# Three-layer graph attention network with edge features over 440 edge slots

A Trainium2 kernel in raw Bass, and a series of changes to it. Each change is traced through the code, then its result is given.

The kernel runs three graph attention layers with 4, 1 and 8 heads; each layer walks `K = 40` batches of `B = 11` edge slots. SP writes the projected rows to a DRAM table, and the Pool queue gathers source rows into `rows`. VectorE, ScalarE and GpSimd share the weighting of rows by `OWNER`. For each slot TensorE multiplies `onehot` with `rows` into a `sum_bank`, and VectorE's `add` accumulates the bank into the slot's block of `sums`, whose number comes from a register row filled from `blk`. The counting semaphores in `ev`, raised by `done` and awaited by `need`, order the engines, each offset by `SEED`.

## The inputs

The reference program's inputs, by name, type and shape:

~~~text
x: float32 [3125, 256]
src: int32 [53125]
dst: int32 [53125]
edge_attr_3: float32 [53125, 3]
L0_gnn_W1: float32 [256, 256]
L0_gnn_a_src1: float32 [4, 64]
L0_gnn_a_dst1: float32 [4, 64]
L0_gnn_b1: float32 [256]
L0_gnn_W2: float32 [256, 256]
L0_gnn_a_src2: float32 [1, 256]
L0_gnn_a_dst2: float32 [1, 256]
L0_gnn_b2: float32 [256]
L1_gnn_W: float32 [256, 256]
L1_gnn_a_src: float32 [8, 32]
L1_gnn_a_dst: float32 [8, 32]
L1_gnn_edge_W: float32 [256, 3]
L1_gnn_edge_b: float32 [256]
L1_gnn_bias: float32 [256]
~~~

## The kernel

This version passes the check below. Parts that the changes do not touch are left out, as marked.

~~~python
from contextlib import ExitStack
import concourse.bass as bass
from concourse import mybir
F32 = mybir.dt.float32
I32 = mybir.dt.int32
BF16 = mybir.dt.bfloat16
ALU = mybir.AluOpType
ACT = mybir.ActivationFunctionType
AX = mybir.AxisListType
P = 128
N = 3125
D = 256
E = 53125
BLOCKS = -(-N // P)
FULL = N // P
REST = N - FULL * P
TILES = -(-E // P)
SLOTS = TILES + BLOCKS - 1
B = 11
K = SLOTS // B
BPAD = 12
Q = SLOTS // 4
BIG = 1.0e30
RING = 3
EPS = 1e-5
SLOPE = 0.2
SEED = 4
GATHERS = ((0, 4), (4, 8), (8, B))
FACES = ((0, 2), (2, 4), (4, 6), (6, 8), (8, 10), (10, B))
G = len(FACES)
assert SLOTS == B * K and SLOTS == 4 * Q and Q <= P
HEADS = (4, 1, 8)
CH = tuple(D // h for h in HEADS)
COLS = (CH[0] + 2, CH[1] + 2, CH[2] + 1)
VALS = tuple(h * c for h, c in zip(HEADS, COLS))
ROW = tuple(v + h for v, h in zip(VALS, HEADS))
VMAX, RMAX = max(VALS), max(ROW)
SELF = (True, True, False)
META = tuple(h + 3 for h in HEADS)
EARLY = (1, 1, 4)
HOTS = ((0, 6), (6, B))
OWNER = ("VAVVAVAVVVV", "VAAAAAAAAAA", "AVAPVPPVPPA")
OWN = tuple({e: tuple(s for s in range(B) if o[s] == e) for e in "VAP"} for o in OWNER)
LEAD = (2, 2, 2)
TROW = 4
XPART = 4
PAIRS = (BLOCKS + 1) // 2
WORK = 6
PEN_F, PEN_B, PEN_L, PEN_R, START = range(5)
AT = (
    dict(tops2=1, links=3, finish=5, mask=6, scores=7, tops=10, hot=4, load=5,
         link=5, exp=7, weights=8, hotT=(3, 4), copy=8,
         endsT=2, cols=4, weightsT=7, hotP=(1, 2), adst=6, scoresT=9),
    dict(tops2=0, links=1, finish=5, mask=6, scores=7, tops=10, hot=3, load=8,
         link=2, exp=7, weights=7, hotT=(0, 1), copy=7,
         endsT=1, cols=4, weightsT=7, hotP=(0, 1), adst=5, scoresT=8),
    dict(tops2=0, links=2, finish=5, mask=10, scores=8, tops=10, hot=6, load=4,
         link=3, exp=6, weights=8, hotT=(2, 5), copy=9,
         endsT=1, cols=4, weightsT=7, hotP=(1, 4), adst=3, scoresT=9),
)
def faces(k):
    if k == 0:
        late = ((6, 0), (7, 1), (8, 2), (9, 3), (10, 4), (10, 5))
        return [(i, 2, i) for i in range(G)] + [(p, 3, i) for p, i in late]
    return [(p, k + 3, i) for i, p in enumerate((0, 2, 4, 6, 8, 9))] if k + 3 < K else []
class Batch:
    def __init__(self, j, u):
        self.j, self.u = (j + u // RING), u % RING
        self.k = self.j * RING + self.u
    def after(self, n):
        return Batch(self.j, self.u + n)
def gat_kernel(nc, x, src, dst, edge_attr, w1, as1, ad1, b1, w2, as2, ad2, b2, w3, as3, ad3, edge_w, edge_b, b3, out):
    ctx = ExitStack()
    with ctx:
        def sb(name, shape, dt=F32):
            return ctx.enter_context(nc.sbuf_tensor(name, shape, dt))
        def dram(name, shape, dt=F32):
            return nc.dram_tensor(name, shape, dt, kind="Internal").ap()
        def sem(name):
            return ctx.enter_context(nc.semaphore(name))
# ... lines 81 to 156 left out
        def part(at, n, p=Q):
            return late[0:p, at:at + n]
# ... lines 159 to 187 left out
        bank = [ctx.enter_context(nc.psum_tensor(f"bank{i}", [P, 512], F32)) for i in range(8)]
        ps_hot, ps_T, ps_e = bank[0], bank[1], bank[2]
        ps_hotb = [[bank[i][:, :].bitcast(BF16) for i in two] for two in ((0, 7), (0, 7), (0, 0))]
        AD, WT, QT, FAC = 0, 264, 352, 440
# ... lines 192 to 232 left out
        s_out = sem("s_out")
        def need(eng, name, count):
            if isinstance(count, int) and count <= 0:
                return
            eng.wait_ge(ev[name], count + SEED)
        def need_apart(eng, *waits):
            for w, c in waits:
                if isinstance(w, str):
                    need(eng, w, c)
                else:
                    eng.wait_ge(w, c)
                if not isinstance(c, int):
                    eng.sem_inc(s_passed[eng], 1)
        def seeded(eng, which):
            for n in which.split():
                eng.sem_inc(ev[n], SEED)
        def done(inst, name):
            return inst.then_inc(ev[name], 1)
        def in_step(*steps):
            for i in range(-BLOCKS, 2 * BLOCKS):
                for body, ahead in steps:
                    if 0 <= i + ahead < BLOCKS:
                        body(i + ahead)
        twos = [range(j, min(j + 2, BLOCKS)) for j in range(0, BLOCKS, 2)]
        def table_written(eng, l):
            for u in range(TROW):
                eng.wait_ge(s_tab[l][u], 16 * len(range(u, BLOCKS, TROW)))
        def weighted(eng, l, k, s):
            e = OWNER[l][s]
            before = sum(K * len(OWN[i][e]) for i in range(l))
            need(eng, {"V": "mulv", "A": "mula", "P": "mulp"}[e],
                 before + k * len(OWN[l][e]) + OWN[l][e].index(s) + 1)
        def sum_bank(l, t, s):
            return ps_sum[l][(t.k * B + s) % len(ps_sum[l])]
        def batches(eng, body):
            for k in range(K):
                body(Batch(k // RING, k % RING), K - k)
        def block_regs(eng, tag):
            return [[eng.alloc_register(f"{tag}{u}_{i}") for i in range(B)] for u in range(RING)]
        MARKS = {}
        block = ctx.enter_context(nc.Block())
        @block.vector
        def _(dve):
            s_passed[dve] = sem("s_passed_dve")
            v = nc.vector
            seeded(dve, "hot sc1 sc2 sc3 sc top0 topf top ends0 ends1 ends2 runl runr rnew rdrop seg1 seg diff mask "
                        "resc mulv add prod dot tad biased h3 selfq selfz selfr e5 e6 e7 e8 sum stat aggr rst shf norm")
            regs = block_regs(dve, "blk_dve")
            step = [0]
            def ch(inst):
                step[0] += 1
                inst.then_inc(p_dve, 1)
                dve.wait_ge(p_dve, step[0])
                return step[0]
            def mark(name):
                MARKS[name] = step[0]
            def ones_cols(l):
                H, V, C = HEADS[l], COLS[l], CH[l]
                for u in range(TROW):
                    ch(v.memset(trow[:, u, 0:H * V].rearrange("p (h c) -> p h c", h=H)[:, :, C:V], 1.0))
            ones_cols(0)
            mark("ONES_DONE")
            def products(l):
                H = HEADS[l]
# ... lines 297 to 418 left out
            for l in range(3):
                H, C, V, VV = HEADS[l], CH[l], COLS[l], VALS[l]
# ... lines 421 to 436 left out
                def heads(t):
                    return t.rearrange("p (h c) -> p h c", h=HEADS[0])
# ... lines 439 to 450 left out
                def elu(b):
                    need(dve, "ex", b + 1)
                    need(dve, "yTp", BLOCKS + b - 2)
                    done(v.scalar_tensor_tensor(yin[:, b % 3, :], expo[:, b % 3, :], -1.0, work2[:, b % 4, :],
                                                ALU.add, ALU.max), "e8")
                def residual(b):
                    need(dve, "self2", b + 1)
                    done(v.scalar_tensor_tensor(nodes[:, b, :], work[:, b % WORK, 0:D], qz[:, 2, b, 0:1],
                                                nodes[:, b, :], ALU.mult, ALU.add), "sum")
                def normalise(b):
                    done(v.tensor_scalar(nodes[:, b, :], nodes[:, b, :], meanvar[:, b, 0:1], rstd[:, b:b + 1],
                                         ALU.subtract, ALU.mult), "norm")
                def split3(b):
                    need(dve, "h2", b + 1)
                    done(v.tensor_tensor(hnode3[:, b, 2, :], hdiff[:, b % 3, :], hnode3[:, b, 1, :], ALU.subtract), "h3")
# ... lines 466 to 508 left out
                def hot(t, l=l):
# ... lines 510 to 515 left out
                    done(v.tensor_scalar(onehotT[:, t.u, :], locb[:, t.u, :], pidx[:, :], None, ALU.is_equal), "hot")
                def scores(t, l=l, H=H, VV=VV):
                    kk = l * K + t.k
                    n = 2 * H if SELF[l] else H
                    sc = score[:, 0, 0:H * B].rearrange("p (h s) -> p s h", h=H)
                    ad = adsum[:, 0:n * B].rearrange("p (s n) -> p s n", s=B)
                    need(dve, "scT", kk)
                    need(dve, "ad", kk + 1)
                    need(dve, "w", kk)
                    done(v.tensor_reduce(ad, ps_e[:, AD:AD + 24 * B].rearrange("p (s i n) -> p s n i", s=B, i=3)[:, :, 0:n, :],
                                         AX.X, ALU.add), "sc1")
                    need(dve, "sc1", kk + 1)
                    dve.wait_ge(s_rows[l][t.u], (t.j + 1) * (16 * B))
                    if SELF[l]:
                        done(v.tensor_copy(score[:, 1, 0:H * B].rearrange("p (h s) -> p s h", h=H), ad[:, :, H:n]),
                             "sc2")
                        done(v.tensor_tensor(sc, rows[:, t.u, :, VV:VV + H], ad[:, :, 0:H], ALU.add), "sc3")
                    else:
                        done(v.tensor_tensor(sc, rows[:, t.u, :, VV:VV + H], ad[:, :, 0:H], ALU.add), "sc2")
                        need(dve, "dot", (t.k + 1) * G)
                        need(dve, "sc2", kk + 1)
                        done(v.tensor_tensor(sc, sc, dots[:, t.u, :, :], ALU.add), "sc3")
                    need(dve, "sc3", kk + 1)
                    s = score[:, 0, 0:H * B]
                    if SELF[l]:
                        need(dve, "sc2", kk + 1)
                    done(v.scalar_tensor_tensor(s, s, SLOPE, s, ALU.mult, ALU.max), "sc")
                def tops(t, l=l, H=H):
                    kk = l * K + t.k
                    R = H * B
                    need(dve, "scp", kk + 1)
                    dve.wait_ge(s_meta[l][t.u], (t.j + 1) * (16 * META[l]))
                    s0 = scoreT[0:R, 0, :]
                    if SELF[l]:
                        done(v.tensor_tensor(top[0:R, 0, :], s0, scoreT[0:R, 1, :], ALU.max), "top0")
                        need(dve, "top0", kk + 1)
                        s0 = top[0:R, 0, :]
                    done(v.tensor_tensor_scan(top[0:R, 1, :], flags[0:R, t.u, PEN_F, :], s0, -BIG,
                                              ALU.add, ALU.max), "topf")
                def tops2(t, l=l, H=H):
                    kk = l * K + t.k
                    R = H * B
# ... lines 558 to 561 left out
                def links(t, l=l, H=H):
                    kk = l * K + t.k
                    R = H * (B + 1)
# ... lines 565 to 573 left out
                def links2(t, l=l, H=H):
                    kk = l * K + t.k
                    R = H * (B + 1)
# ... lines 577 to 592 left out
                def finish_tops(t, l=l, H=H):
                    kk = l * K + t.k
                    R = H * B
# ... lines 596 to 606 left out
                def mask(t, l=l, H=H):
                    kk = l * K + t.k
                    R = H * B
                    need(dve, "exp", kk + 1)
                    done(v.tensor_tensor(expT[0:R, 1, :], expT[0:R, 1, :], flags[0:R, t.u, START, :], ALU.mult),
                         "mask")
                def rescale(t, left, l=l, H=H, V=V, VV=VV):
                    kk = l * K + t.k
                    if left > 1:
# ... lines 616 to 623 left out
                def mul(t, s, l=l, H=H, V=V):
# ... lines 625 to 628 left out
                    done(v.tensor_tensor(r, r, w.to_broadcast([P, H, n]), ALU.mult), "mulv")
                def add(t, s, l=l, VV=VV):
                    kk = l * K + t.k
                    b = dve.snap(regs[t.u][s], min_val=0, max_val=BLOCKS - 1)
                    a = sums[:, bass.ds(b * VV, VV)]
                    need(dve, "agg", kk * B + s + 1)
                    if s:
                        need(dve, "add", kk * B + s)
                    else:
                        need(dve, "resc", kk + 1)
                    done(v.tensor_tensor(a, a, sum_bank(l, t, s)[:, 0:VV], ALU.add), "add")
# ... lines 640 to 654 left out
                def bias_add(b, l=l):
                    if b == 0:
                        need(dve, "yTp", (1 if l == 0 else 3) * BLOCKS)
                    done(v.tensor_tensor(nodes[:, b, :], nodes[:, b, :], bias[:, 1 if l == 0 else 2, :], ALU.add), "biased")
                def load(t):
                    dve.load(regs[t.u], blk[0:1, bass.ds(t.k * BPAD, B)])
                def period(t, left, l=l):
# ... lines 662 to 666 left out
                    for s in range(B):
                        if left > 1:
# ... lines 669 to 673 left out
                            if s == AT[l]["finish"]:
                                finish_tops(n1)
                            if s == AT[l]["mask"] and SELF[l]:
                                mask(n1)
                        if s + LEAD[l] in OWN[l]["V"]:
                            mul(t, s + LEAD[l])
                        if left > 1 and s + LEAD[l] - B in OWN[l]["V"]:
                            mul(n1, s + LEAD[l] - B)
                        if s == AT[l]["hot"]:
                            if l < 2 and left > 3:
                                hot(n3)
                            elif l == 2 and left > 4:
                                hot(n4)
                        if left > 1 and s == AT[l]["load"]:
                            load(n1)
                        now = [(k, i) for p, k, i in plan if p + 1 == s]
                        for k, i in now:
                            dot(Batch(k // RING, k % RING), i)
                        if left > 2:
                            if s == AT[l]["scores"]:
                                scores(n2)
                            if s == AT[l]["tops"]:
                                tops(n2)
                        add(t, s)
                        if left <= 2 and l != 1:
                            i = (2 - left) * B + s
                            bias_add(i)
                            if i + 2 * B < BLOCKS:
                                bias_add(i + 2 * B)
                        for k, i in now:
                            dot2(Batch(k // RING, k % RING), i)
                    for p, k, i in plan:
                        if p == B - 1:
# ... lines 707 to 716 left out
                def dots_of(t, *groups):
                    for i in groups:
                        dot(t, i)
                        dot2(t, i)
# ... lines 721 to 752 left out
            def residual2(b):
                need(dve, "scl", b + 1)
                done(v.tensor_tensor(nodes[:, b, :], nodes[:, b, :], work[:, b % WORK, 0:D], ALU.add), "sum")
# ... lines 756 to 772 left out
        def _(sp):
            s_passed[sp] = sem("s_passed_sp")
            left = TILES * P - E
            last = TILES - left
            sp.wait_ge(p_pool, 1)
            sp.dma_start(dst_all[0:P - 1, :], dst[0:(P - 1) * TILES].rearrange("(p t) -> p t", t=TILES)).then_inc(s_dst, 16)
            sp.dma_start(dst_all[P - 1:P, 0:last], dst[(P - 1) * TILES:E].rearrange("(a n) -> a n", a=1)
                         ).then_inc(s_dst, 16)
            sp.dma_start(wts[0][:, :, 0:D], w1.rearrange("(c p) n -> p c n", p=P)).then_inc(s_w0, 16)
            for i, a in enumerate((as1, ad1)):
                sp.dma_start(avec[:, i, :], a.rearrange("h c -> (h c)").partition_broadcast(P)).then_inc(s_avec[0], 16)
            sp.dma_start(dst_pad[0:E], dst).then_inc(s_dpad, 16)
            sp.wait_ge(p_pool, 4)
            sp.dma_start(dst_pad[E:].rearrange("(a n) -> a n", a=1), tail_i[:, 0:left]).then_inc(s_dpad, 16)
            sp.dma_start(src_pad[0:E], src).then_inc(s_pad, 16)
            sp.dma_start(src_pad[E:].rearrange("(a n) -> a n", a=1), tail_i[:, P:P + left]).then_inc(s_pad, 16)
            sp.dma_start(wts[1][:, :, 0:D], w2.rearrange("(c p) n -> p c n", p=P)).then_inc(s_w, 16)
            sp.dma_start(w3in, w3.rearrange("(c p) n -> p c n", p=P)).then_inc(s_w, 16)
            for l, pair in ((1, (as2, ad2)), (2, (as3, ad3))):
                for i, a in enumerate(pair):
                    sp.dma_start(avec[:, 2 * l + i, :], a.rearrange("h c -> (h c)").partition_broadcast(P)
                                 ).then_inc(s_avec[l], 16)
            sp.dma_start(attr_pad[0:3 * E], edge_attr.rearrange("e j -> (e j)")).then_inc(s_apad, 16)
            sp.dma_start(attr_pad[3 * E:].rearrange("(a n) -> a n", a=1), tail_f[:, 0:3 * left]).then_inc(s_apad, 16)
            def edge_features():
                sp.wait_ge(p_dve, MARKS["PARTS_DONE"])
                for i in range(3):
                    for j in range(3):
                        sp.dma_start(attrT_d[3 * i + j, :].rearrange("(c q e) -> q c e", c=4, q=Q),
                                     attr_p[:, i, :, j, :]).then_inc(s_parts, 16)
                        sp.dma_start(edgew3[9 * i + 3 * j:9 * i + 3 * j + 3, :], edgew_p[0:3, i, :]
                                     ).then_inc(s_parts, 16)
                    sp.dma_start(edgew3[27 + i:28 + i, :], edgew_p[3:4, i, :]).then_inc(s_parts, 16)
            for l in range(3):
                H = HEADS[l]
# ... lines 808 to 818 left out
                def meta(t, l=l, H=H):
# ... lines 820 to 822 left out
                    for h in range(H):
                        sp.dma_start(flags[h * B:(h + 1) * B, t.u, :, :].rearrange("p t e -> p (t e)"),
                                     flags_d[bass.ds(t.k * B, B), :]).then_inc(s_meta[l][t.u], 16)
                    for i, at in ((0, 1), (1, 0)):
                        row = chain_d[i:i + 1, bass.ds(t.k * B, B)]
                        sp.dma_start(chain[0:1, t.u, i, 0:H, at:at + B],
                                     row.unsqueeze(1).to_broadcast([1, H, B])).then_inc(s_meta[l][t.u], 16)
                    sp.dma_start(carry[:, t.u, :], carry_d[bass.ds(t.k * B, 1), :, :].rearrange("a r e -> (a r) e")).then_inc(s_meta[l][t.u], 16)
                def write(b, u, l=l):
                    need(sp, "tval", l * BLOCKS + b + 1)
                    sp.dma_start(table[l][b * P:(b + 1) * P, :], trow[:, u, 0:ROW[l]]).then_inc(s_tab[l][u], 16)
# ... lines 834 to 867 left out
        def _(pool):
# ... lines 869 to 873 left out
            g.memset(tail_i[:, P:2 * P], 0).then_inc(p_pool, 1)
            g.memset(tail_f[:, :], 0.0).then_inc(p_pool, 1)
            g.memset(nodes[:, FULL, :], 0.0).then_inc(p_pool, 1)
            g.memset(misc[:, 48:64], -2.0).then_inc(p_pool, 1)
            g.memset(ident[:, :], 0.0).then_inc(p_pool, 1)
            g.iota(iota[:, :], [[1, P]], base=0, channel_multiplier=0,
                   allow_small_or_imprecise_dtypes=True).then_inc(p_pool, 1)
            g.iota(siota, [[B, K], [1, BPAD]], base=0, channel_multiplier=0,
                   allow_small_or_imprecise_dtypes=True).then_inc(p_pool, 1)
            g.iota(siota2, [[1, SLOTS]], base=0, channel_multiplier=0,
                   allow_small_or_imprecise_dtypes=True).then_inc(p_pool, 1)
            g.iota(misc[:, 0:1], [[0, 1]], base=0, channel_multiplier=1,
                   allow_small_or_imprecise_dtypes=True).then_inc(p_pool, 1)
            g.iota(misc[:, 4:8], [[Q, 4]], base=0, channel_multiplier=1,
                   allow_small_or_imprecise_dtypes=True).then_inc(p_pool, 1)
            g.memset(eps[:, :], EPS)
            g.memset(ones[:, :], 1.0).then_inc(p_pool, 1)
# ... lines 891 to 903 left out
            pool.wait_ge(s_pad, 32)
            pool.wait_ge(s_apad, 32)
            tcol = misc[:, 16:20].bitcast(I32)
            def tiles(to, frm, got):
                for c in range(4):
                    g.indirect_dma_start(out=to(c), out_offset=None, in_=frm,
                                         in_offset=bass.IndirectOffsetOnAxis(ap=tcol[0:Q, c:c + 1], axis=0)
                                         ).then_inc(got, 16)
# ... lines 912 to 929 left out
            for l in range(3):
                base = l * BLOCKS
                if l == 1:
                    pool.wait_ge(s_flag, 16 * 5)
                    g.memset(attrT[:, :, :], 1.0).then_inc(p_pool, 1)
                    H, C, V = HEADS[0], COLS[0], CH[0]
                    def self_mul(b):
                        need(pool, "e5", b + 1 - WORK)
                        done(g.tensor_tensor(work[:, b % WORK, 0:D].rearrange("p (h c) -> p h c", h=H),
                                             selfs[0][:, b, :].rearrange("p (h c) -> p h c", h=H)[:, :, 0:V],
                                             qz[:, 0, b, 0:H].unsqueeze(2).to_broadcast([P, H, V]), ALU.mult), "selfm")
# ... lines 941 to 949 left out
                    def self_mul2(b):
                        need(pool, "sum", b + 1 - WORK)
                        done(g.tensor_tensor(work[:, b % WORK, 0:D], selfs[1][:, b, 0:D],
                                             qz[:, 0, b, 0:1].to_broadcast([P, D]), ALU.mult), "selfm")
                    def self_add2(b):
                        need(pool, "selfm", BLOCKS + b + 1)
                        done(g.tensor_tensor(work[:, b % WORK, 0:D], work[:, b % WORK, 0:D],
                                             sums[:, b * VALS[1]:b * VALS[1] + D], ALU.add), "self2")
# ... lines 958 to 966 left out
                if l:
                    need(pool, "selfz", l)
                    need(pool, "selfa" if l == 1 else "self2", BLOCKS)
                    g.memset(sums[:, :], 0.0).then_inc(p_pool, 1)
                if l == 2:
                    need(pool, "h1", BLOCKS)
# ... lines 973 to 984 left out
                def mul(t, s, l=l):
                    H, V = HEADS[l], COLS[l]
# ... lines 987 to 991 left out
                def period(t, left, l=l):
                    for s in OWN[l]["P"]:
                        mul(t, s)
                    if left > 3:
                        gather(t.after(3))
                batches(pool, period)
            def scale2(b):
                need(pool, "sum", BLOCKS + b + 1 - WORK)
                a = sums[:, b * VALS[2]:(b + 1) * VALS[2]].rearrange("p (h c) -> p h c", h=8)[:, :, 0:CH[2]]
                done(g.tensor_tensor(work[:, b % WORK, 0:D].rearrange("p (h c) -> p h c", h=8), a,
                                     qz[:, 2, b, :].unsqueeze(2).to_broadcast([P, 8, CH[2]]), ALU.mult), "scl")
            need(pool, "selfr", 3)
            for b in range(BLOCKS):
                scale2(b)
        @block.scalar
        def _(act):
            s_passed[act] = sem("s_passed_act")
            a = nc.scalar
            def fetch(i):
                lo, hi = i * XPART, (i + 1) * XPART
                nc.scalar.dma_start(nodes[:, lo:hi, :], x[lo * P:hi * P, :].rearrange("(b p) f -> p b f", p=P)
                                    ).then_inc(s_x[i], 16)
                if hi == FULL:
                    nc.scalar.dma_start(nodes[0:REST, FULL, :], x[FULL * P:N, :]).then_inc(s_x[i], 16)
            fetch(0)
            act.wait_ge(s_dst, 32)
            act.wait_ge(s_w0, 16)
            act.wait_ge(p_pool, 5)
            fetch(1)
            seeded(act, "link hotT scp rscale exp w mula enc yT tval ex h2 std norm2")
            for l in range(3):
                H, C, V = HEADS[l], CH[l], COLS[l]
                base = l * BLOCKS
                def exponent(b):
                    need(act, "e7", b + 1)
                    need(act, "e8", b - 2)
                    done(a.activation(expo[:, b % 3, :], work3[:, b % 3, :], ACT.Exp), "ex")
                def turned(b, base=base):
                    need(act, "yp", base + b - 2)
                    need(act, "yTp", base + b + 1)
                    done(a.copy(yT[:, b % 3, :, :].rearrange("p c n -> p (c n)"), ps_yT[b % 2][:, 0:2 * P]), "yT")
                def store(b, l=l, H=H, C=C, V=V, base=base):
                    need(act, "yp", base + b + 1)
                    if b >= TROW:
                        act.wait_ge(s_tab[l][b % TROW], 16 * (b // TROW))
                    row, y = trow[:, b % TROW, :], ps_y[b % 2]
                    a.copy(ntab[:, b, 0:2 * H], y[:, D:D + 2 * H])
                    if l == 2:
                        need(act, "h1", b - 3)
                        a.copy(hnode3[:, b, 0, :], y[:, 0:D])
                    a.copy(row[:, H * V:H * V + H], y[:, D:D + H])
                    done(a.copy(row[:, 0:H * V].rearrange("p (h c) -> p h c", h=H)[:, :, 0:C],
                                y[:, 0:D].rearrange("p (h c) -> p h c", h=H)), "tval")
                def deviation(blocks, first):
                    need(act, "aggr", first + blocks[-1] + 1)
                    done(a.activation(rstd[:, blocks[0]:blocks[-1] + 1], meanvar[:, blocks[0]:blocks[-1] + 1, 1],
                                      ACT.Sqrt, bias=eps[:, :]), "std")
                def split2(b):
                    need(act, "h1", b + 1)
                    done(a.copy(hnode3[:, b, 1, :], hdiff[:, b % 3, :]), "h2")
# ... lines 1052 to 1058 left out
                    def more(b):
                        if b % XPART == 0 and (b // XPART + 2) * XPART < FULL:
                            fetch(b // XPART + 2)
# ... lines 1062 to 1072 left out
                def hotT(t, g, l=l):
                    kk = l * K + t.k
                    lo, hi = HOTS[g]
                    need(act, "hotp", 2 * kk + g + 1)
                    need(act, "agg", (kk - 2) * B)
                    done(a.copy(onehot[:, t.u, lo:hi, :].rearrange("p s e -> p (s e)"),
                                ps_hotb[l][g][:, 0:(hi - lo) * P]), "hotT")
                def scores(t, l=l, H=H):
                    kk = l * K + t.k
                    n = 2 if SELF[l] else 1
                    need(act, "scT", kk + 1)
                    done(a.copy(scoreT[0:H * B, 0:n, :].rearrange("p a e -> p (a e)"),
                                ps_T[0:H * B, 0:n * P]), "scp")
                def link(t, l=l, H=H):
                    kk = l * K + t.k
                    need(act, "runr", kk + 1)
                    need(act, "col", kk)
                    for i in range(2):
                        r = a.copy(linkrow[0:1, i, 0:H * B].rearrange("p (h s) -> p h s", h=H),
                                   runs[0:1, i, 0:H * (B + 1)].rearrange("p (h s) -> p h s", h=H)[:, :, i:i + B])
                    done(r, "link")
                def rescale(t, l=l, H=H):
                    kk = l * K + t.k
                    need(act, "rdrop", kk + 1)
                    need(act, "fac", kk)
                    done(a.activation(scale[0:1, 0:H], drop[0:1, 0:H], ACT.Exp), "rscale")
                def expw(t, l=l, H=H):
                    kk = l * K + t.k
                    n = 2 if SELF[l] else 1
                    need(act, "diff", kk + 1)
                    done(a.activation(expT[0:H * B, 0:n, :], expT[0:H * B, 0:n, :], ACT.Exp), "exp")
                def weights(t, l=l, H=H, V=V):
                    kk = l * K + t.k
                    need(act, "wp", kk + 1)
                    if SELF[l]:
                        a.copy(rows[:, t.u, :, 0:H * V].rearrange("p s (h c) -> p h s c", h=H)[:, :, :, V - 1],
                               ps_e[:, QT:QT + H * B].rearrange("p (h s) -> p h s", h=H))
                    done(a.copy(wgt[:, t.u, 0:H * B], ps_e[:, WT:WT + H * B]), "w")
                def mul(t, s, l=l, H=H, V=V):
                    need(act, "w", l * K + t.k + 1)
                    n = V - 1 if SELF[l] else V
                    for h in range(H):
                        r = rows[:, t.u, s, h * V:h * V + n]
                        i = a.activation(r, r, ACT.Copy, scale=wgt[:, t.u, h * B + s:h * B + s + 1])
                    done(i, "mula")
                def encode(t, i):
                    n = t.k * G + i
                    w = (FACES[i][1] - FACES[i][0]) * D
                    need(act, "facep", n + 1)
                    need(act, "dot", n - 1)
                    done(a.activation(prod[:, i % 2, 0:w], ps_enc[:, 0:w], ACT.Relu), "enc")
                def period(t, left, l=l):
                    n1, n2 = t.after(1), t.after(2)
                    plan = faces(t.k) if l == 2 else []
                    for s in range(B):
                        if left > 1:
                            if s == AT[l]["link"]:
                                link(n1)
                                rescale(n1)
                            if s == AT[l]["exp"]:
                                expw(n1)
                            if s == AT[l]["weights"]:
                                weights(n1)
                        if left > 2 and s == AT[l]["copy"]:
                            scores(n2)
                        for p, k, i in plan:
                            if p == s:
                                encode(Batch(k // RING, k % RING), i)
                        if s + LEAD[l] in OWN[l]["A"]:
                            mul(t, s + LEAD[l])
                        if left > 1 and s + LEAD[l] - B in OWN[l]["A"]:
                            mul(n1, s + LEAD[l] - B)
                        if left > 2 and s in AT[l]["hotT"]:
                            hotT(n2, AT[l]["hotT"].index(s))
                def encodes(t, *groups):
                    for i in groups:
                        encode(t, i)
                t0, t1 = Batch(0, 0), Batch(0, 1)
                if l < 2:
                    for t in (t0, t1):
                        for g in range(2):
                            hotT(t, g)
                    for f in (scores, link, rescale, expw, weights):
                        f(t0)
                else:
                    encodes(t0, *range(G))
                    scores(t0)
                    hotT(t0, 0)
                    encodes(t1, 0)
                    hotT(t0, 1)
                    encodes(t1, 1)
                    link(t0)
                    rescale(t0)
                    hotT(t1, 0)
                    encodes(t1, 2)
                    expw(t0)
# ... lines 1169 to 1181 left out
                for b in twos[j - 1] if j else ():
                    need(act, "shf", j)
                    done(a.activation(nodes[:, b, :], nodes[:, b, :], ACT.Identity, bias=shift[:, b:b + 1],
                                      scale=rstd[:, b:b + 1]), "norm2")
        @block.tensor
        def _(pe):
            s_passed[pe] = sem("s_passed_pe")
            m = nc.tensor
            seeded(pe, "hotp ad scT endp fac col wp agg facep encp yTp yp")
            regs = block_regs(pe, "blk_pe")
            pe.wait_ge(p_pool, 21)
            def boundaries():
                pe.wait_ge(p_dve, MARKS["COUNT_DONE"])
                m.matmul(ps_e[0:BLOCKS - 1, 0:1], counts, ones[:, :], start=True, stop=True).then_inc(p_pe, 1)
            def slot_blocks():
                pe.wait_ge(p_dve, MARKS["GT_DONE"])
                m.matmul(ps_T[0:1, 0:K * BPAD], ones[0:BLOCKS - 1, :], slot_gt, start=True, stop=True).then_inc(p_pe, 1)
                for c in range(4):
                    m.matmul(ps_hot[0:Q, c:c + 1], slot_gt2[:, c * Q:(c + 1) * Q], ones[0:BLOCKS - 1, :],
                             start=True, stop=True).then_inc(p_pe, 1)
            def turn_w3():
                pe.wait_ge(p_dve, MARKS["TILE_DONE"])
                pe.wait_ge(s_w, 32)
                for c in range(2):
                    for o in range(2):
                        m.transpose(bank[0][:, c * D + o * P:c * D + (o + 1) * P], w3in[:, o, c * P:(c + 1) * P],
                                    ident[:, :]).then_inc(p_pe, 1)
            def neighbours():
                pe.wait_ge(p_dve, MARKS["KEY_DONE"])
# ... lines 1211 to 1217 left out
            def sources():
                pe.wait_ge(p_dve, MARKS["SRC_DONE"])
                for c in range(4):
                    m.transpose(bank[7][:, c * Q:(c + 1) * Q], srcf[:, c, :], ident[0:Q, 0:Q]).then_inc(p_pe, 1)
            between = {6: boundaries, 7: slot_blocks, 10: turn_w3, 16: neighbours, 17: sources}
            for l in range(3):
                H, C, V, VV = HEADS[l], CH[l], COLS[l], VALS[l]
# ... lines 1225 to 1261 left out
                                        identb[:, :])
                    done(r, "hotp")
                def adst(t, l=l, H=H):
                    kk = l * K + t.k
                    need(pe, "hot", kk + 1)
                    need(pe, "w", kk - 1)
                    need(pe, "resc", kk - 1)
                    need(pe, "sc1", kk)
                    for s in range(B):
                        b = pe.snap(regs[t.u][s], min_val=0, max_val=BLOCKS - 1)
                        r = m.matmul(ps_e[:, AD + s * 24:AD + (s + 1) * 24], onehotT[:, t.u, s * P:(s + 1) * P],
                                     dtab3[:, bass.ds(b, 1), :, :].rearrange("p a i n -> p (a i n)"),
                                     start=True, stop=True)
                    done(r, "ad")
                def scoresT(t, l=l, H=H):
                    kk = l * K + t.k
                    need_apart(pe, ("sc", kk + 1), ("diff", kk))
                    for i in range(2 if SELF[l] else 1):
                        r = m.transpose(ps_T[0:H * B, i * P:(i + 1) * P], score[:, i, 0:H * B], ident[:, :])
                    done(r, "scT")
                def endsT(t, l=l, H=H):
                    kk = l * K + t.k
                    need_apart(pe, ("top", kk + 1))
                    for i, e in enumerate((P - 1, 0)):
                        r = m.transpose(ps_row[:, i * 8 * B:i * 8 * B + H * B], top[0:H * B, 2, e:e + 1],
                                        ident[0:H * B, 0:H * B])
                    done(r, "endp")
                def cols(t, l=l, H=H):
# ... lines 1290 to 1294 left out
                def factor(t, l=l, H=H):
# ... lines 1296 to 1300 left out
                    m.matmul(ps_e[:, FAC:FAC + H], carry[:, t.u, :], scale[:, 0:H],
                             start=True, stop=True).then_inc(ev["fac"], 1)
                def weightsT(t, l=l, H=H):
                    kk = l * K + t.k
                    need_apart(pe, ("exp", kk + 1), ("w", kk))
                    m_ = m.transpose(ps_e[:, WT:WT + H * B], expT[0:H * B, 0, :], ident[0:H * B, 0:H * B])
                    if SELF[l]:
                        need_apart(pe, ("mask", kk + 1))
                        m_ = m.transpose(ps_e[:, QT:QT + H * B], expT[0:H * B, 1, :], ident[0:H * B, 0:H * B])
                    done(m_, "wp")
                def sum_slot(t, s, l=l, VV=VV):
                    i = (l * K + t.k) * B + s
                    if s == 0:
                        need(pe, "hotT", 2 * (l * K + t.k) + 2)
                    weighted(pe, l, t.k, s)
                    need(pe, "add", i + 1 - len(ps_sum[l]))
                    done(m.matmul(sum_bank(l, t, s)[:, 0:VV], onehot[:, t.u, s, :], rows[:, t.u, s, 0:VV],
                                  start=True, stop=True), "agg")
                def encode(t, i):
                    n = t.k * G + i
                    if i == 0:
                        pe.wait_ge(s_early[2][t.u], (t.j + 1) * 16 * EARLY[2])
                        need(pe, "hot", 2 * K + t.k + 1)
                    need(pe, "enc", n)
                    lo, hi = FACES[i]
                    for s in range(lo, hi):
                        r = m.matmul(ps_enc[:, (s - lo) * D:(s - lo + 1) * D], attrT[:, t.u, s * P:(s + 1) * P],
                                     edgew3[:, :], start=True, stop=True)
                    done(r, "facep")
                    need(pe, "prod", n - 1)
                    for s in range(lo, hi):
                        b = pe.snap(regs[t.u][s], min_val=0, max_val=BLOCKS - 1)
                        for j in range(3):
                            r = m.matmul(ps_hdst[i % 2][:, (s - lo) * D:(s - lo + 1) * D],
                                         onehotT[:, t.u, s * P:(s + 1) * P],
                                         hnode3[:, bass.ds(b, 1), j, :].rearrange("p a f -> p (a f)"),
                                         start=(j == 0), stop=(j == 2))
                    done(r, "encp")
                def load(t):
                    pe.load(regs[t.u], blk[0:1, bass.ds(t.k * BPAD, B)])
                def small(t, s, left, l=l):
                    n1, n2 = t.after(1), t.after(2)
                    if left > 1:
                        if s == AT[l]["endsT"]:
                            endsT(n1)
                        if s == AT[l]["cols"]:
                            cols(n1)
                            factor(n1)
                        if s == AT[l]["weightsT"]:
                            weightsT(n1)
                    if left > 2:
                        if s in AT[l]["hotP"]:
                            hot(n2, AT[l]["hotP"].index(s))
                        if s == AT[l]["adst"]:
                            adst(n2)
                        if s == AT[l]["scoresT"]:
                            scoresT(n2)
                def period(t, left, l=l):
                    n3, n4 = t.after(3), t.after(4)
                    if left > 3 and l < 2:
                        load(n3)
                    for s in range(B):
                        if l == 2:
                            small(t, s, left)
                        sum_slot(t, s)
                        if l < 2:
                            small(t, s, left)
                            continue
                        if t.k == 0 and s == 5:
                            load(n3)
                        for p, k, i in faces(t.k):
                            if p == s:
                                encode(Batch(k // RING, k % RING), i)
                        if left > 4 and s == B - 1:
                            load(n4)
                need(pe, "tad", l + 1)
                t0, t1, t2 = (Batch(0, k) for k in range(3))
                if l < 2:
                    for t in (t0, t1):
                        for g in range(2):
                            hot(t, g)
                    for t in (t0, t1, t2):
                        load(t)
                    adst(t0)
                    for f in (scoresT, endsT, cols, factor):
# ... lines 1386 to 1389 left out
                else:
                    need(pe, "h3", BLOCKS)
                    pe.wait_ge(s_parts, 16 * 21)
                    load(t0)
                    for i in range(G):
                        encode(t0, i)
# ... lines 1396 to 1416 left out
_INS = ("x", "src", "dst", "edge_attr_3", "L0_gnn_W1", "L0_gnn_a_src1", "L0_gnn_a_dst1", "L0_gnn_b1", "L0_gnn_W2",
        "L0_gnn_a_src2", "L0_gnn_a_dst2", "L0_gnn_b2", "L1_gnn_W", "L1_gnn_a_src", "L1_gnn_a_dst", "L1_gnn_edge_W",
        "L1_gnn_edge_b", "L1_gnn_bias")
def kernel(**inputs):
# ... lines 1421 to 1425 left out
    for name in _INS:
        a = np.ascontiguousarray(inputs[name])
        arrays[f"in_{name}"] = a
        args.append(nc.dram_tensor(f"in_{name}", a.shape, mybir.dt.from_np(a.dtype), kind="ExternalInput").ap())
    out = nc.dram_tensor("out", (N, D), F32, kind="ExternalOutput").ap()
# ... lines 1431 to 1434 left out
~~~

## The check

Each version is built for the chip and then run in the instruction-level simulator with its race detector on. The run must end, and the outputs must be finite and agree with the reference within bounds. A version can fail by a data race (a PSUM bank conflict among them), a semaphore race, a deadlock, NaN or inf, wrong values, a read of memory that it has not written, or a refusal by the build. The simulator fills memory that was never written with NaN and refuses most reads of bytes that still belong to an earlier tile.

## Change 1, to the kernel above

~~~diff
--- before.py
+++ after.py
@@ -42,6 +42,7 @@
 OWNER = ("VAVVAVAVVVV", "VAAAAAAAAAA", "AVAPVPPVPPA")
 OWN = tuple({e: tuple(s for s in range(B) if o[s] == e) for e in "VAP"} for o in OWNER)
 LEAD = (2, 2, 2)
+INBANK = ((), (), (1, 3, 5, 7, 9))
 TROW = 4
 XPART = 4
 PAIRS = (BLOCKS + 1) // 2
@@ -694,7 +695,8 @@
                                 scores(n2)
                             if s == AT[l]["tops"]:
                                 tops(n2)
-                        add(t, s)
+                        if s not in INBANK[l]:
+                            add(t, s)
                         if left <= 2 and l != 1:
                             i = (2 - left) * B + s
                             bias_add(i)
@@ -1019,8 +1021,9 @@
             act.wait_ge(p_pool, 5)
             fetch(1)
             seeded(act, "link hotT scp rscale exp w mula enc yT tval ex h2 std norm2")
+            regs = block_regs(act, "blk_act")
             for l in range(3):
-                H, C, V = HEADS[l], CH[l], COLS[l]
+                H, C, V, VV = HEADS[l], CH[l], COLS[l], VALS[l]
                 base = l * BLOCKS
                 def exponent(b):
                     need(act, "e7", b + 1)
@@ -1115,6 +1118,13 @@
                         r = rows[:, t.u, s, h * V:h * V + n]
                         i = a.activation(r, r, ACT.Copy, scale=wgt[:, t.u, h * B + s:h * B + s + 1])
                     done(i, "mula")
+                def place(t, s, l=l, VV=VV):
+                    i = (l * K + t.k) * B + s
+                    b = act.snap(regs[t.u][s], min_val=0, max_val=BLOCKS - 1)
+                    need(act, "agg", i + 1)
+                    done(a.copy(sums[:, bass.ds(b * VV, VV)], sum_bank(l, t, s)[:, 0:VV]), "add")
+                def load(t):
+                    act.load(regs[t.u], blk[0:1, bass.ds(t.k * BPAD, B)])
                 def encode(t, i):
                     n = t.k * G + i
                     w = (FACES[i][1] - FACES[i][0]) * D
@@ -1125,6 +1135,10 @@
                     n1, n2 = t.after(1), t.after(2)
                     plan = faces(t.k) if l == 2 else []
                     for s in range(B):
+                        if s - 1 in INBANK[l]:
+                            place(t, s - 1)
+                        if l == 2 and left > 1 and s == AT[l]["load"] + 1:
+                            load(n1)
                         if left > 1:
                             if s == AT[l]["link"]:
                                 link(n1)
@@ -1156,6 +1170,7 @@
                         f(t0)
                 else:
                     encodes(t0, *range(G))
+                    load(t0)
                     scores(t0)
                     hotT(t0, 0)
                     encodes(t1, 0)
@@ -1314,8 +1329,17 @@
                         need(pe, "hotT", 2 * (l * K + t.k) + 2)
                     weighted(pe, l, t.k, s)
                     need(pe, "add", i + 1 - len(ps_sum[l]))
-                    done(m.matmul(sum_bank(l, t, s)[:, 0:VV], onehot[:, t.u, s, :], rows[:, t.u, s, 0:VV],
-                                  start=True, stop=True), "agg")
+                    alone = s not in INBANK[l]
+                    r = m.matmul(sum_bank(l, t, s)[:, 0:VV], onehot[:, t.u, s, :], rows[:, t.u, s, 0:VV],
+                                 start=True, stop=alone)
+                    if alone:
+                        done(r, "agg")
+                def sum_before(t, s, l=l, VV=VV):
+                    i = (l * K + t.k) * B + s
+                    b = pe.snap(regs[t.u][s], min_val=0, max_val=BLOCKS - 1)
+                    need(pe, "add", i)
+                    done(m.matmul(sum_bank(l, t, s)[:, 0:VV], ident[:, :], sums[:, bass.ds(b * VV, VV)],
+                                  start=False, stop=True), "agg")
                 def encode(t, i):
                     n = t.k * G + i
                     if i == 0:
@@ -1371,6 +1395,8 @@
                         for p, k, i in faces(t.k):
                             if p == s:
                                 encode(Batch(k // RING, k % RING), i)
+                        if s in INBANK[l]:
+                            sum_before(t, s)
                         if left > 4 and s == B - 1:
                             load(n4)
                 need(pe, "tad", l + 1)
~~~

For the odd slots 1 to 9 of the last layer, the change drops the VectorE `add`, has `sum_before` add the old `sums` block inside the PSUM bank, and has ScalarE's `place` copy it back. Two things are to be checked: whether `regs[t.u]` on TensorE still holds batch `t`'s blocks when `sum_before` snaps it, and whether the bank's partial sum survives from `sum_slot` to `sum_before`.

TensorE has three register rows, and `load(t)` fills `regs[t.u]` with `t.u` equal to `t.k % 3`. In the last layer `load(n3)` runs in period 0 at `s == 5`, before `sum_before(t, 5)`, and puts batch 3 over batch 0 in row 0. At `s == B - 1` of each period with `left > 4`, `load(n4)` runs, so batch `k + 3` has replaced batch `k` before period `k` begins, for `k` from 1 to 36. `encode` uses the row that way, since `faces(k)` hands it batch `k + 3`. `sum_before` therefore snaps the block of a slot 33 further on.

The bank itself holds. `sum_slot` writes columns 0 to 263 with `start=True`; until `sum_before` adds with `start=False`, TensorE issues only `encode`'s matmuls, into `ps_enc` and `ps_hdst`.

With 440 slots for 25 blocks, a block has 17.6 slots on average, and 33 slots reach past that into another block. The bank then receives that block's sums. `place`, whose ScalarE registers hold batch `t`, copies the bank over the right block, whose earlier accumulation is lost, so `out` is wrong.

Verdict: it gives wrong values.

Result: the version gave wrong values.

~~~text
output 0 (3125, 256): relative error 3.814e-01 (under 2e-2 is asked for); farthest at (841, 93): -1.2997066974639893 for 1.7867506742477417
~~~

## Change 2, to the kernel above

~~~diff
--- before.py
+++ after.py
@@ -42,6 +42,7 @@
 OWNER = ("VAVVAVAVVVV", "VAAAAAAAAAA", "AVAPVPPVPPA")
 OWN = tuple({e: tuple(s for s in range(B) if o[s] == e) for e in "VAP"} for o in OWNER)
 LEAD = (2, 2, 2)
+INBANK = ((), (), (1, 3, 5, 7, 9))
 TROW = 4
 XPART = 4
 PAIRS = (BLOCKS + 1) // 2
@@ -267,8 +268,8 @@
         def batches(eng, body):
             for k in range(K):
                 body(Batch(k // RING, k % RING), K - k)
-        def block_regs(eng, tag):
-            return [[eng.alloc_register(f"{tag}{u}_{i}") for i in range(B)] for u in range(RING)]
+        def block_regs(eng, tag, ring=RING):
+            return [[eng.alloc_register(f"{tag}{u}_{i}") for i in range(B)] for u in range(ring)]
         MARKS = {}
         block = ctx.enter_context(nc.Block())
         @block.vector
@@ -694,7 +695,8 @@
                                 scores(n2)
                             if s == AT[l]["tops"]:
                                 tops(n2)
-                        add(t, s)
+                        if s not in INBANK[l]:
+                            add(t, s)
                         if left <= 2 and l != 1:
                             i = (2 - left) * B + s
                             bias_add(i)
@@ -1019,8 +1021,9 @@
             act.wait_ge(p_pool, 5)
             fetch(1)
             seeded(act, "link hotT scp rscale exp w mula enc yT tval ex h2 std norm2")
+            regs = block_regs(act, "blk_act")
             for l in range(3):
-                H, C, V = HEADS[l], CH[l], COLS[l]
+                H, C, V, VV = HEADS[l], CH[l], COLS[l], VALS[l]
                 base = l * BLOCKS
                 def exponent(b):
                     need(act, "e7", b + 1)
@@ -1115,6 +1118,13 @@
                         r = rows[:, t.u, s, h * V:h * V + n]
                         i = a.activation(r, r, ACT.Copy, scale=wgt[:, t.u, h * B + s:h * B + s + 1])
                     done(i, "mula")
+                def place(t, s, l=l, VV=VV):
+                    i = (l * K + t.k) * B + s
+                    b = act.snap(regs[t.u][s], min_val=0, max_val=BLOCKS - 1)
+                    need(act, "agg", i + 1)
+                    done(a.copy(sums[:, bass.ds(b * VV, VV)], sum_bank(l, t, s)[:, 0:VV]), "add")
+                def load(t):
+                    act.load(regs[t.u], blk[0:1, bass.ds(t.k * BPAD, B)])
                 def encode(t, i):
                     n = t.k * G + i
                     w = (FACES[i][1] - FACES[i][0]) * D
@@ -1125,6 +1135,10 @@
                     n1, n2 = t.after(1), t.after(2)
                     plan = faces(t.k) if l == 2 else []
                     for s in range(B):
+                        if s - 1 in INBANK[l]:
+                            place(t, s - 1)
+                        if l == 2 and left > 1 and s == AT[l]["load"] + 1:
+                            load(n1)
                         if left > 1:
                             if s == AT[l]["link"]:
                                 link(n1)
@@ -1156,6 +1170,7 @@
                         f(t0)
                 else:
                     encodes(t0, *range(G))
+                    load(t0)
                     scores(t0)
                     hotT(t0, 0)
                     encodes(t1, 0)
@@ -1188,7 +1203,7 @@
             s_passed[pe] = sem("s_passed_pe")
             m = nc.tensor
             seeded(pe, "hotp ad scT endp fac col wp agg facep encp yTp yp")
-            regs = block_regs(pe, "blk_pe")
+            regs = block_regs(pe, "blk_pe", RING + 1)
             pe.wait_ge(p_pool, 21)
             def boundaries():
                 pe.wait_ge(p_dve, MARKS["COUNT_DONE"])
@@ -1268,7 +1283,7 @@
                     need(pe, "resc", kk - 1)
                     need(pe, "sc1", kk)
                     for s in range(B):
-                        b = pe.snap(regs[t.u][s], min_val=0, max_val=BLOCKS - 1)
+                        b = pe.snap(regs[t.k % (RING + 1)][s], min_val=0, max_val=BLOCKS - 1)
                         r = m.matmul(ps_e[:, AD + s * 24:AD + (s + 1) * 24], onehotT[:, t.u, s * P:(s + 1) * P],
                                      dtab3[:, bass.ds(b, 1), :, :].rearrange("p a i n -> p (a i n)"),
                                      start=True, stop=True)
@@ -1314,8 +1329,17 @@
                         need(pe, "hotT", 2 * (l * K + t.k) + 2)
                     weighted(pe, l, t.k, s)
                     need(pe, "add", i + 1 - len(ps_sum[l]))
-                    done(m.matmul(sum_bank(l, t, s)[:, 0:VV], onehot[:, t.u, s, :], rows[:, t.u, s, 0:VV],
-                                  start=True, stop=True), "agg")
+                    alone = s not in INBANK[l]
+                    r = m.matmul(sum_bank(l, t, s)[:, 0:VV], onehot[:, t.u, s, :], rows[:, t.u, s, 0:VV],
+                                 start=True, stop=alone)
+                    if alone:
+                        done(r, "agg")
+                def sum_before(t, s, l=l, VV=VV):
+                    i = (l * K + t.k) * B + s
+                    b = pe.snap(regs[t.k % (RING + 1)][s], min_val=0, max_val=BLOCKS - 1)
+                    need(pe, "add", i)
+                    done(m.matmul(sum_bank(l, t, s)[:, 0:VV], ident[:, :], sums[:, bass.ds(b * VV, VV)],
+                                  start=False, stop=True), "agg")
                 def encode(t, i):
                     n = t.k * G + i
                     if i == 0:
@@ -1329,7 +1353,7 @@
                     done(r, "facep")
                     need(pe, "prod", n - 1)
                     for s in range(lo, hi):
-                        b = pe.snap(regs[t.u][s], min_val=0, max_val=BLOCKS - 1)
+                        b = pe.snap(regs[t.k % (RING + 1)][s], min_val=0, max_val=BLOCKS - 1)
                         for j in range(3):
                             r = m.matmul(ps_hdst[i % 2][:, (s - lo) * D:(s - lo + 1) * D],
                                          onehotT[:, t.u, s * P:(s + 1) * P],
@@ -1337,7 +1361,7 @@
                                          start=(j == 0), stop=(j == 2))
                     done(r, "encp")
                 def load(t):
-                    pe.load(regs[t.u], blk[0:1, bass.ds(t.k * BPAD, B)])
+                    pe.load(regs[t.k % (RING + 1)], blk[0:1, bass.ds(t.k * BPAD, B)])
                 def small(t, s, left, l=l):
                     n1, n2 = t.after(1), t.after(2)
                     if left > 1:
@@ -1371,6 +1395,8 @@
                         for p, k, i in faces(t.k):
                             if p == s:
                                 encode(Batch(k // RING, k % RING), i)
+                        if s in INBANK[l]:
+                            sum_before(t, s)
                         if left > 4 and s == B - 1:
                             load(n4)
                 need(pe, "tad", l + 1)
~~~

The change moves the last layer's odd-slot accumulation from VectorE into the PSUM bank, with ScalarE's `place` writing `sums`, and gives TensorE `RING + 1` rows of block registers. Two things are to be checked: whether `regs[t.k % (RING + 1)]` holds batch `t`'s blocks at every snap in `adst`, `encode` and `sum_before`, and whether `add`, incremented by two engines, counts slots in order.

`load`, `adst`, `encode` and `sum_before` all index by `t.k % (RING + 1)`, so batch `k` shares its row only with batches a multiple of four away. In the last layer batch `k + 4` is loaded by `load(n4)` at `s == B - 1` of period `k`. `sum_before` last snaps batch `k` at `s == 9` of that period; `adst` and `encode` took it in period `k - 2` or before. In period 0 `load(n3)` fills row 3 at `s == 5`, ahead of the first `encode` of batch 3 at position 6. In the first two layers `load(n3)` writes row `(k + 3) % 4` while `adst(n2)` snaps row `(k + 2) % 4`. Every snap reads its own batch.

For an odd slot with global index `i`, `sum_before` waits for `add` at `i`, and only its matmul raises `agg` to `i + 1`. `place` waits for that, so its increment is number `i + 1`. VectorE's `add` for the next, even slot waits for `kk * B + s`, which includes it. Two incrementing engines thus count slots strictly in order, and reads and writes of `sums` alternate safely.

Verdict: it passes the check.

Result: the version passed the check.

## Change 3, to the kernel above

~~~diff
--- before.py
+++ after.py
@@ -782,18 +782,19 @@
             for i, a in enumerate((as1, ad1)):
                 sp.dma_start(avec[:, i, :], a.rearrange("h c -> (h c)").partition_broadcast(P)).then_inc(s_avec[0], 16)
             sp.dma_start(dst_pad[0:E], dst).then_inc(s_dpad, 16)
-            sp.wait_ge(p_pool, 4)
+            sp.wait_ge(p_pool, 3)
             sp.dma_start(dst_pad[E:].rearrange("(a n) -> a n", a=1), tail_i[:, 0:left]).then_inc(s_dpad, 16)
             sp.dma_start(src_pad[0:E], src).then_inc(s_pad, 16)
             sp.dma_start(src_pad[E:].rearrange("(a n) -> a n", a=1), tail_i[:, P:P + left]).then_inc(s_pad, 16)
             sp.dma_start(wts[1][:, :, 0:D], w2.rearrange("(c p) n -> p c n", p=P)).then_inc(s_w, 16)
             sp.dma_start(w3in, w3.rearrange("(c p) n -> p c n", p=P)).then_inc(s_w, 16)
+            sp.wait_ge(p_pool, 8)
+            sp.dma_start(attr_pad[0:3 * E], edge_attr.rearrange("e j -> (e j)")).then_inc(s_apad, 16)
+            sp.dma_start(attr_pad[3 * E:].rearrange("(a n) -> a n", a=1), tail_f[:, 0:3 * left]).then_inc(s_apad, 16)
             for l, pair in ((1, (as2, ad2)), (2, (as3, ad3))):
                 for i, a in enumerate(pair):
                     sp.dma_start(avec[:, 2 * l + i, :], a.rearrange("h c -> (h c)").partition_broadcast(P)
                                  ).then_inc(s_avec[l], 16)
-            sp.dma_start(attr_pad[0:3 * E], edge_attr.rearrange("e j -> (e j)")).then_inc(s_apad, 16)
-            sp.dma_start(attr_pad[3 * E:].rearrange("(a n) -> a n", a=1), tail_f[:, 0:3 * left]).then_inc(s_apad, 16)
             def edge_features():
                 sp.wait_ge(p_dve, MARKS["PARTS_DONE"])
                 for i in range(3):
~~~

The change lowers SP's wait before the padding copies to 3 on `p_pool`, and issues the `attr_pad` copies before the later `avec` loads, behind a new wait for 8. Two things are to be checked: whether `p_pool` at 3 means that both halves of `tail_i` are filled, and whether `p_pool` reaches 8, with `tail_f` filled, without depending on anything SP issues after that wait.

Pool raises `p_pool` in program order: the Trainium skill's TensorE and GPSIMD pages say that each Q7 core is strictly first in, first out, and that an instruction completes when all eight are done. In the kernel above the last wait before the copy out of `tail_f` is for 4, so the `tail_f` memset lies within the first four increments. The memset of `tail_i[:, P:2 * P]` stands directly before it, within the first three. The other half is read behind the same wait for 4, and no printed Pool line from that memset to the `ones` memset writes it, so its fill comes earlier still. A count of 3 covers both halves.

After `tail_f` nine more increments follow, from the `nodes` memset to the `ones` memset, with no `pool.wait_ge` among them. Pool therefore passes 8 with `tail_f` long filled. Its waits for `s_pad` and `s_apad` stand after all of these, and SP issues the `src_pad` copies before its new wait.

The later `avec` loads keep their own `s_avec[l]` increments and are only issued later, so no circle forms.

Verdict: it passes the check.

Result: the version passed the check.
